# A change to a kernel

A Trainium2 kernel in raw Bass for eight cores. Each change is traced through the code before it is run; then its result is given, and at the end why.

## The inputs

From the reference program:

~~~python
kernel_name = 'mk_conv_preact_d2_conv_nchw8_758457'
_drawn_inputs = setup_inputs
def setup_inputs(seed: int = 0):
    np.random.seed(seed)
    _w = jnp.asarray
    def _rec_inputs():
        import jax
        import jax.numpy as jnp
        _gk = jax.random.key(seed)
        x = 1.508e-05 + 1 * jax.random.normal(jax.random.fold_in(_gk, 1), (8, 8, 1024, 1024), jnp.float32)
        return x
    x = _rec_inputs()
    def _L0_conv_setup():
        import jax, jax.numpy as jnp
        from jax import lax
        import numpy as np
        K = 13
        SIGMA = 6.0
        C = 8
        PAD = K // 2
        def _scipy_gaussian_kernel_2d(kernel_size: int, sigma: float) -> np.ndarray:
            radius = int(4.0 * sigma + 0.5)
            x = np.arange(-radius, radius + 1, dtype=np.float64)
            g1d = np.exp(-0.5 / (sigma * sigma) * x * x)
            g1d /= g1d.sum()
            delta = np.zeros(kernel_size, dtype=np.float64)
            delta[kernel_size // 2] = 1.0
            padded = np.pad(delta, radius, mode='symmetric')
            k1d = np.convolve(padded, g1d, mode='valid')
            k2d = np.outer(k1d, k1d)
            return k2d.astype(np.float32)
        key = jax.random.key(seed)
        x = jax.random.normal(key, (8, C, 1024, 1024), dtype=jnp.float32)
        k2d = _scipy_gaussian_kernel_2d(K, SIGMA)
        w = jnp.tile(jnp.asarray(k2d)[None, None], (C, 1, 1, 1))
        return {'x': x, 'w': w}
    _L0_conv_all = _L0_conv_setup()
    _L0_conv_in = {k: v for k, v in _L0_conv_all.items() if k in ('w', )}
    del _L0_conv_all
    def _L1_conv_setup():
        import jax, jax.numpy as jnp
        import numpy as np
        from jax import lax
        TEMPERATURE = 1.0
        def binarize(w, temperature=TEMPERATURE):
            replace = jnp.clip(w, -1.0, 1.0)
            mean = jnp.mean(jnp.abs(w), axis=(-1, -2, -3), keepdims=True)
            binary = jnp.sign(jnp.clip(w / max(temperature, 0.0), -1.0, 1.0))
            return (lax.stop_gradient(binary - replace) + replace) * mean
        key = jax.random.key(seed)
        k1, k2, k3 = jax.random.split(key, 3)
        x = jax.random.normal(k1, (16, 8, 1024, 1024), dtype=jnp.float32)
        weight = jax.random.normal(k2, (8, 8, 3, 3), dtype=jnp.float32)
        bias = jax.random.normal(k3, (8,), dtype=jnp.float32)
        return {'x': x, 'weight': weight, 'bias': bias}
    _L1_conv_all = _L1_conv_setup()
    _L1_conv_in = {k: v for k, v in _L1_conv_all.items() if k in ('weight', 'bias', )}
    del _L1_conv_all
    return {
        "x": x,
        "L0_conv_w": _L0_conv_in["w"],
        "L1_conv_weight": _L1_conv_in["weight"],
        "L1_conv_bias": _L1_conv_in["bias"],
    }
def setup_inputs(seed=0):
    import zlib
    import numpy as np
    out = dict(_drawn_inputs(seed))
    spreads = {}
    factors = {'L0_conv_w': 24.349}
    for name, (base, spread) in spreads.items():
        noise = np.random.default_rng([zlib.crc32(name.encode()), seed]).standard_normal(out[name].shape)
        drawn = base * np.exp(spread * noise) if base else spread * noise
        out[name] = jnp.asarray(drawn.astype(out[name].dtype))
    for name, factor in factors.items():
        out[name] = (out[name] * factor).astype(out[name].dtype)
    return out
~~~

## The kernel

This version passes the check below. Parts that the changes do not touch are left out, as marked.

~~~python
CORES, C, H, W = 8, 8, 1024, 1024
NCH = C
GROUP_CH = 2
NG = NCH // GROUP_CH
P = 128
K0, PAD0 = 13, 6
RB, CB = 16, 8
A_OUT, J_OUT = H // RB, W // CB
J_IN = J_OUT + 2
CH = CB // 2
P_HALF = RB * CH
SUB = 2
PAIRS = A_OUT // SUB
A_IN = A_OUT + 1
PARTS = 3
MID, DOWN, UP = range(PARTS)
BLK_W = 3 * P
NB = 2 * BLK_W
TAP_SPLIT = (RB - PAD0) * CB
NW = PARTS * BLK_W
XCOLS = A_IN * J_IN
EDGE = (H * W - (A_IN - 2) * RB * (J_IN - 3) * CB) // P
P_T = 8
A_T = SUB * P_T
TILES = PAIRS // P_T
CHUNKS = NCH * TILES
GROUP_CHUNKS = GROUP_CH * TILES
STEPS = PARTS * TILES
PIECES = 2 * TILES
PIECE_ROWS = [A_T // 2 * n for n in range(PIECES)] + [A_IN]
PX = P_T * J_IN
PY = P_T * J_OUT
ROW_ORDER = (1, 0)
NBN = 16
UNIT_STEPS = (2,) * 13 + (3, 3)
WEIGHT_STEP = (8, 5)
RING = 6
LEAD = 4
Y_TILES = 3
SIGNS_CHUNK = CHUNKS - GROUP_CHUNKS
GSCALE = 16.0
WSCALE = 1024.0
EPS = 1e-5
WIN, STEP = 16, 14
NWIN = (H - WIN) // STEP + 1
UNITS = -(-NWIN // 2)
UN = 8
Y1_GAP = 17
FIRST_PIECES = ((slice(0, 1), slice(0, CB // 2)), (slice(0, 1), slice(CB // 2, CB)), (slice(1, 2), slice(0, CB)))
def build(nc, xb, edge, band, w0, centre, bias0, band1, band1_edge, w1, bias1, gmask, y1, y2):
    from contextlib import ExitStack
    from concourse import mybir
    F32, F16 = mybir.dt.float32, mybir.dt.float16
    ALU, ACT, AX = mybir.AluOpType, mybir.ActivationFunctionType, mybir.AxisListType
    def after(engine, signal, count):
        if count > 0:
            engine.wait_ge(signal, count)
    with ExitStack() as ctx:
        def sb(name, shape, dt=F32):
            return ctx.enter_context(nc.sbuf_tensor(name, shape, dt))
        def sem(name):
            return ctx.enter_context(nc.semaphore(name))
        acc = ctx.enter_context(nc.psum_tensor("acc", [P, 8, 512], F32))
        xs = [sb(f"x{s}", [P, XCOLS]) for s in range(3)]
        xv = [x[:].rearrange("p (a j) -> p a j", a=A_IN) for x in xs]
        mixed = sb("mixed", [P, 2 * PX])
        halves = sb("halves", [P, RING * 2 * PX], F16)
        hi = [halves[:, (2 * r) * PX:(2 * r + 1) * PX] for r in range(RING)]
        lo = [halves[:, (2 * r + 1) * PX:(2 * r + 2) * PX] for r in range(RING)]
        sides = sb("sides", [P, RING * PX], F16)
        side = [sides[:, r * PX:(r + 1) * PX] for r in range(RING)]
        half = [sb(f"half{s}", [P, PY]) for s in range(2)]
        square_buf = sb("square_buf", [P, 2 * PY], F16)
        yst = sb("yst", [P, Y_TILES * SUB * PY])
        bandf = sb("bandf", [P, NB])
        weights = [sb(f"weights{s}", [P, 2 * NW], F16) for s in range(2)]
        whi = [w[:, 0:NW] for w in weights]
        wlo = [w[:, NW:] for w in weights]
        both = [w[:].rearrange("p (h n) -> p h n", h=2) for w in weights]
        ctr = sb("ctr", [P, 2 * P])
        edge_buf = sb("edge_buf", [P, 2 * GROUP_CH * EDGE])
        edges = [edge_buf[:, s * GROUP_CH * EDGE:(s + 1) * GROUP_CH * EDGE] for s in range(2)]
        w0_first, w0_rest = [t.rearrange("p (c k) -> p c k", k=K0 * K0) for t in (
            half[0][:, 0:GROUP_CH * K0 * K0], yst[:, 0:(NCH - GROUP_CH) * K0 * K0])]
        xbn = sb("xbn", [P, (2 * NBN + 1) * 6])
        mv, wmax, bias_c = sb("mv", [P, 2]), sb("wmax", [P, C]), sb("bias_c", [P, NCH])
        average = sb("average", [P, P])
        act_gate = sb("act_gate", [P, 1])
        vpart, dev, var, root, rroot, twice, rsig, sigma, total = [
            sb(n, [P, 1]) for n in ("vpart", "dev", "var", "root", "rroot", "twice", "rsig", "sigma",
                                    "total")]
        mean, unmean = [sb(n, [P, NG]) for n in ("mean", "unmean")]
        gain = [sb(f"gain{s}", [P, 1]) for s in range(2)]
        wgain = [sb(f"wgain{s}", [P, 1]) for s in range(2)]
        unscale, level, unlevel = [sb(n, [P, NCH]) for n in ("unscale", "level", "unlevel")]
        ysum, ysq = sb("ysum", [P, SUB * CHUNKS]), sb("ysq", [P, SUB * CHUNKS])
        UC = 2 * W
        JP = J_OUT + 2
        yin = [xs[2 * (s // 4)][:, (s % 4) * UC:(s % 4 + 1) * UC] for s in range(UN)]
        u_parts = [xs[1][:, s * 2 * CB * JP:(s + 1) * 2 * CB * JP].bitcast(F16)
                   .rearrange("p (w h c j) -> p w h c j", w=2, h=2, c=CB) for s in range(4)]
        u_nrm = [halves[:, s * 2 * UC:(s + 1) * 2 * UC].bitcast(F32) for s in range(2)]
        yout = [yst[:, s * UC:(s + 1) * UC] for s in range(3)] + [mixed[:, 0:UC]]
        NB1 = 3 * P
        b1f, pos = [xs[2][:, n * NB1:(n + 1) * NB1] for n in range(2)]
        NE1 = 3 * 2 * C
        edge1, edge_pos = [sb(n, [P, NE1]) for n in ("edge1", "edge_pos")]
        sign = sb("sign", [P, NB1], F16)
        w1s = sb("w1s", [P, C * 9])
        wabs, oscale, bias_p = sb("wabs", [P, 1]), sb("oscale", [P, 1]), sb("bias_p", [P, 1])
# ... lines 111 to 130 left out
        hi_ready, lo_ready = sem("hi_ready"), sem("lo_ready")
        side_ready = [sem(f"side_ready{r}") for r in range(RING)]
        part_done, half_ready, rows_ready, squared = (
            sem("part_done"), sem("half_ready"), sem("rows_ready"), sem("squared"))
# ... lines 135 to 143 left out
        stored = [sem(f"stored{s}") for s in range(4)]
        def part_rows(t):
            return t.rearrange("p (a j) -> p a j", j=J_IN)
        def part_source(n, part):
            if part == DOWN:
                return part_rows(mixed[:, n % 2 * PX:(n % 2 + 1) * PX])
            return x_rows(n, 1 if part == MID else 0)
        def x_rows(n, d):
            a = A_T * (n % TILES) + d
            return xv[n // TILES % 3][:, a:a + SUB * (P_T - 1) + 1:SUB, :]
        def y_rows(n, i):
            s = n % Y_TILES
            tile = yst[:, s * SUB * PY:(s + 1) * SUB * PY].rearrange("p (a j) -> p a j", j=J_OUT)
            return tile[:, i::SUB, :]
        def half_rows(n):
            return half[n % 2][:].rearrange("p (a j) -> p a j", j=J_OUT)
        def sums(part):
            return acc[:, 2 * part:2 * part + 2, :].rearrange("p b (a j) -> p (b a) j", j=J_OUT)
        mean_of_all, var_of_all = acc[:, 2 * PARTS, 0:1], acc[:, 2 * PARTS + 1, 0:1]
        mean_sums = acc[:, 2 * PARTS, 0:2 * NCH]
        def piece_of(k, n):
            return piece_loaded[k % 3][n], 16 * (k // 3 + 1)
        def tile_stored(n):
            return y_stored[n % Y_TILES], 16 * (n // Y_TILES + 1)
        def windows(u):
            return range(min(2, NWIN - 2 * u))
        def unit_added(u):
            return added[u % UN], u // UN + 1
        def unit_stored(u):
            twice = (u % 4 == 0) + (u == UNITS - 1)
            return stored[u % 4], 16 * (u // 4 + 1 + twice)
        block = ctx.enter_context(nc.Block())
        @block.sync
        def _(sp):
            def load_piece(k, n):
                cols = slice(PIECE_ROWS[n] * J_IN, PIECE_ROWS[n + 1] * J_IN)
                sp.dma_start(xs[k % 3][:, cols], xb[k, :, cols]).then_inc(piece_loaded[k % 3][n], 16)
            def load_w0(dst, k0, k1, loaded):
                sp.dma_start(dst, w0[k0:k1].partition_broadcast(P)).then_inc(loaded, 16)
            def load_band(k):
                after(sp, wlo_ready, k)
                sp.dma_start(bandf[:], band[k]).then_inc(band_loaded, 16)
            def load_edge(g):
                sp.dma_start(edges[g % 2], edge[g]).then_inc(edge_loaded[g % 2], 16)
            def stack_side(m):
                r = m % RING
                sp.wait_ge(hi_ready, m + 1)
                sp.dma_start(side[r][0:P_HALF], hi[r][0:P_HALF]).then_inc(side_ready[r], 16)
                sp.wait_ge(lo_ready, m + 1)
                sp.dma_start(side[r][P_HALF:P], lo[r][0:P_HALF]).then_inc(side_ready[r], 16)
            def store_tile(n):
                k, t = divmod(n, TILES)
                s, q = n % Y_TILES, RB * A_T * t
                tile = yst[:, s * SUB * PY:(s + 1) * SUB * PY]
                sp.wait_ge(rows_ready, SUB * (n + 1))
                rows = y1[k:k + 1, q:q + RB * A_T, :].rearrange("k (a r) w -> (k r) a w", r=RB)
                rows = rows.rearrange("r a (c j) -> r c a j", c=CB)
                rows = rows.rearrange("r c a j -> (r c) a j")
                sp.dma_start(rows, tile.rearrange("p (a j) -> p a j", a=A_T)).then_inc(y_stored[s], 16)
            def load_unit(u):
                s = u % UN
                if u >= UN:
                    sp.wait_ge(*unit_added(u - UN))
                for w in windows(u):
                    q = STEP * (2 * u + w)
                    sp.dma_start(yin[s][:, w * W:(w + 1) * W],
                                 y1[:, q:q + WIN, :].rearrange("c q w -> q c w")).then_inc(yin_loaded[s], 16)
            for n in range(PIECES):
                load_piece(0, n)
            load_edge(0)
            for n in range(PIECES):
                load_piece(1, n)
            load_w0(w0_first, 0, GROUP_CH, w0_first_loaded)
            load_band(0)
            sp.dma_start(ctr[:], centre).then_inc(const_loaded, 16)
            sp.dma_start(bias_c[:], bias0).then_inc(const_loaded, 16)
            load_w0(w0_rest, GROUP_CH, NCH, w0_rest_loaded)
            for n in range(PIECES - LEAD):
                load_piece(2, n)
            LEAD_U = UN
            FIRST_UNITS = range(PARTS * CHUNKS - LEAD, PARTS * CHUNKS)
            for m in range(-LEAD, PARTS * CHUNKS):
                ahead, part = divmod(m + LEAD, PARTS)
                k, t = divmod(ahead, TILES)
                if m % PARTS == UP and m >= PARTS:
                    store_tile(m // PARTS - 1)
                if m in FIRST_UNITS:
                    sp.wait_ge(*tile_stored(CHUNKS - TILES))
                    load_unit(FIRST_UNITS.index(m))
                if ahead < CHUNKS:
# ... lines 234 to 236 left out
                    if m == PARTS * SIGNS_CHUNK:
                        for dst, src in ((b1f, band1), (edge1[:], band1_edge), (w1s[:], w1), (bias_p[:], bias1),
                                         (mask[:], gmask)):
                            sp.dma_start(dst, src).then_inc(signs_loaded, 16)
                    if m == UP:
                        load_band(1)
                        load_edge(1)
                    if part in (MID, DOWN) and 1 <= ahead <= (NCH - 3) * TILES:
                        load_piece((ahead - 1) // TILES + 3, 2 * ((ahead - 1) % TILES) + part)
                    if t == 1 and part == UP and 1 <= k < NCH - 1:
                        load_band(k + 1)
                    g, first = divmod(ahead, GROUP_CHUNKS)
                    if first == 0 and part == UP and 1 <= g < NG - 1:
                        load_edge(g + 1)
            store_tile(CHUNKS - 1)
            sp.wait_ge(signs_ready, 1)
            for u in range(4, LEAD_U):
                load_unit(u)
            for n in range(CHUNKS - Y_TILES, CHUNKS):
                sp.wait_ge(*tile_stored(n))
            for u in range(LEAD_U, UNITS):
                load_unit(u)
            for s in range(4):
                sp.wait_ge(*unit_stored(UNITS - 4 + (s - UNITS) % 4))
        @block.gpsimd
        def _(pool):
            def mix(n, part):
                if part == DOWN:
                    k, t = divmod(n, TILES)
                    for i in range(2 * t, min(2 * t + 3, PIECES)):
                        pool.wait_ge(*piece_of(k, i))
                    after(pool, lo_ready, PARTS * (n - 2) + DOWN + 1)
                else:
                    pool.wait_ge(mixed_ready, 2 * n + 1)
                nc.gpsimd.tensor_tensor(part_source(n, part), x_rows(n, 2 if part == DOWN else 0), x_rows(n, 1),
                                        ALU.subtract).then_inc(mixed_ready, 1)
            nc.gpsimd.memset(average[:], 1.0 / P).then_inc(average_ready, 1)
            for n in range(CHUNKS):
                mix(n, DOWN)
                if n % GROUP_CHUNKS == 0:
                    pool.wait_ge(part_mean_ready, n // GROUP_CHUNKS + 1)
                mix(n, UP)
        @block.tensor
        def _(pe):
            def average_means(g):
                pe.wait_ge(part_mean_ready, g + 1)
                nc.tensor.matmul(mean_of_all, average[:], mv[:, 0:1], start=True, stop=True).then_inc(mean_summed, 1)
            def average_vars(g):
                pe.wait_ge(part_var_ready, g + 1)
                nc.tensor.matmul(var_of_all, average[:], vpart[:], start=True, stop=True).then_inc(var_summed, 1)
            pe.wait_ge(average_ready, 1)
            average_means(0)
            average_vars(0)
            for m in range(PARTS * CHUNKS):
                n, part = divmod(m, PARTS)
                k, r = n // TILES, m % RING
                g, tile = divmod(n, GROUP_CHUNKS)
                if g + 1 < NG and (tile, part) == (GROUP_CHUNKS - 3, UP):
                    average_means(g + 1)
                if g + 1 < NG and (tile, part) == (GROUP_CHUNKS - 2, DOWN):
                    average_vars(g + 1)
                if part == MID:
                    after(pe, half_ready, n)
                    pe.wait_ge(weights_ready, k + 1)
                else:
                    after(pe, rows_ready, SUB * (n - 1) + part)
                pe.wait_ge(lo_ready, m + 1)
                for wt, srcs in ((whi, (hi, lo)), (wlo, (hi,))):
                    for j in range(2):
                        for src in srcs:
                            for a in (0, 4):
                                w = part * BLK_W + j * P
                                nc.tensor.matmul(sums(part)[:, a:a + 4, :], wt[k % 2][:, w:w + P],
                                                 part_rows(src[r])[:, a:a + 4, j:j + J_OUT],
                                                 start=(j == 0 and wt is whi and src is hi), stop=False)
                pe.wait_ge(side_ready[r], 32 * (m // RING + 1))
                for wt in (whi, wlo):
                    for a in (0, 4):
                        w = part * BLK_W + 2 * P
                        mm = nc.tensor.matmul(sums(part)[:, a:a + 4, :], wt[k % 2][:, w:w + P],
                                              part_rows(side[r])[:, a:a + 4, 2:2 + J_OUT],
                                              start=False, stop=wt is wlo)
                mm.then_inc(part_done, 1)
            pe.wait_ge(signs_ready, 1)
            pe.wait_ge(half_ready, CHUNKS)
            pe.wait_ge(rows_ready, SUB * CHUNKS)
            pe.wait_ge(sums_ready, 1)
            nc.tensor.matmul(mean_sums, average[:], part_sums[:], start=True, stop=True).then_inc(sums_done, 1)
            def convolve(u, wins, halves=(0, 1), first_halves=False):
                for tap in (1, 0, 2):
                    wt = sign[:, tap * P:(tap + 1) * P]
                    if first_halves and tap != 1:
                        pe.wait_ge(first_split_ready, 1)
                    for win in wins:
                        for part in range(2):
                            src = u_parts[u % 4][:, win, part]
                            first, last = tap == 1 and part == 0, tap == 2 and part == 1
                            for half in halves:
                                if first_halves and tap == 1:
                                    pe.wait_ge((first_hi_ready, first_lo_ready)[part], half + 1)
                                out = acc[:, 4 * (u % 2) + 2 * win + half, :]
                                c0, c1 = 4 * half, 4 * half + 4
                                if tap == 0 and half == 0:
                                    nc.tensor.matmul(out[:, J_OUT:], wt, src[:, 0:3, 1:1 + J_OUT],
                                                     start=False, stop=False)
                                    mm = nc.tensor.matmul(out[:, 0:J_OUT], wt, src[:, CB - 1, 0:J_OUT],
                                                          start=False, stop=False)
                                elif tap == 2 and half == 1:
                                    nc.tensor.matmul(out[:, 0:3 * J_OUT], wt, src[:, 5:8, 1:1 + J_OUT],
                                                     start=False, stop=False)
                                    mm = nc.tensor.matmul(out[:, 3 * J_OUT:], wt, src[:, 0, 2:2 + J_OUT],
                                                          start=False, stop=last)
                                else:
                                    mm = nc.tensor.matmul(out, wt, src[:, c0 + tap - 1:c1 + tap - 1, 1:1 + J_OUT],
                                                          start=first, stop=last)
                return mm
            convolve(0, (0,), first_halves=True)
            pe.wait_ge(u_split_ready, 1)
            convolve(0, (1,)).then_inc(u_conv_done, 1)
            for u in range(1, UNITS):
                pe.wait_ge(u_split_ready, u + 1)
                if u >= 2:
                    pe.wait_ge(*unit_added(u - 2))
                if u + 1 < UNITS:
                    convolve(u, windows(u)).then_inc(u_conv_done, 1)
                else:
                    for half in range(2):
                        convolve(u, windows(u), (half,)).then_inc(u_conv_done, 1)
        @block.scalar
        def _(act):
            def take_root(g):
                act.wait_ge(var_ready, g + 1)
                nc.scalar.activation(root[:], var[:], ACT.Sqrt).then_inc(root_ready, 1)
            def centre(n):
                g = n // GROUP_CHUNKS
                act.wait_ge(mixed_ready, 2 * (n + 1))
                act.wait_ge(mean_ready, g + 1)
                src = part_source(n, MID)
                nc.scalar.activation(src, src, ACT.Identity, bias=unmean[:, g:g + 1]).then_inc(centred, 1)
            def high_part(m):
                n, part = divmod(m, PARTS)
                g = n // GROUP_CHUNKS
                if part == MID:
                    act.wait_ge(centred, n + 1)
                else:
                    act.wait_ge(mixed_ready, 2 * n + part)
                act.wait_ge(gain_ready, g + 1)
                after(act, part_done, m - RING + 1)
                nc.scalar.activation(part_rows(hi[m % RING]), part_source(n, part), ACT.Identity,
                                     scale=gain[g % 2][:]).then_inc(hi_ready, 1)
            def copy_half(n):
                k = n // TILES
                act.wait_ge(part_done, PARTS * n + MID + 1)
                after(act, rows_ready, SUB * (n - 1))
                nc.scalar.activation(half_rows(n), sums(MID), ACT.Identity, bias=level[:, k:k + 1],
                                     scale=unscale[:, k:k + 1]).then_inc(half_ready, 1)
            def square_rows(n, i):
                k, done = n // TILES, SUB * n + ROW_ORDER.index(i)
                junk = square_buf[:, done % 2 * PY:(done % 2 + 1) * PY].rearrange("p (a j) -> p a j", j=J_OUT)
                act.wait_ge(rows_ready, done + 1)
                after(act, squared, done - 1)
                nc.scalar.activation(junk, y_rows(n, i), ACT.Square, bias=unlevel[:, k:k + 1],
                                     accum_out=ysq[:, done:done + 1]).then_inc(squared, 1)
            def high_weights(k):
                act.wait_ge(wgain_ready, k + 1)
                act.wait_ge(centre_added, k + 1)
                after(act, part_done, STEPS * (k - 1))
                nc.scalar.activation(whi[k % 2][:, DOWN * BLK_W:], bandf[:], ACT.Identity,
                                     scale=wgain[k % 2][:]).then_inc(whi_ready, 1)
            act.wait_ge(act_gate_ready, 1)
# ... lines 407 to 415 left out
            for n in range(CHUNKS):
                k, t = divmod(n, TILES)
                g, tile = divmod(n, GROUP_CHUNKS)
                for part in range(PARTS):
                    m = PARTS * n + part
                    if part == DOWN:
                        copy_half(n)
                    if m + LEAD < PARTS * CHUNKS:
                        if (m + LEAD) % PARTS == MID:
                            centre((m + LEAD) // PARTS)
                        high_part(m + LEAD)
                    if k + 1 < NCH and m % STEPS == WEIGHT_STEP[(k + 1) % GROUP_CH] + 1:
                        high_weights(k + 1)
                    if part == MID and n >= 1:
                        square_rows(n - 1, 1)
                    if part == UP and n >= 1:
                        square_rows(n - 1, 0)
                    if part == DOWN and tile == GROUP_CHUNKS - 2 and g + 1 < NG:
                        take_root(g + 1)
            square_rows(CHUNKS - 1, 1)
            square_rows(CHUNKS - 1, 0)
            def split_unit(u):
# ... lines 438 to 440 left out
                if u == 2:
                    act.wait_ge(first_lo_ready, 3)
                else:
                    act.wait_ge(u_lo_ready, u - 2)
                nc.scalar.activation(u_nrm[u % 2][:, 0:nw * W], yin[v][:, 0:nw * W], ACT.Identity, bias=shift_n[:],
# ... lines 446 to 448 left out
                act.wait_ge(u_norm_ready, u - 1)
                nc.scalar.activation(u_parts[u % 4][:, 0:nw, 0, :, 1:1 + J_OUT],
                                     u_nrm[u % 2].rearrange("p (w c j) -> p w c j", w=2, c=CB)[:, 0:nw],
                                     ACT.Identity).then_inc(u_hi_ready, 1)
            def first_high(u, ws, cs, ready):
                dst = u_parts[u][:, ws, 0, cs, 1:1 + J_OUT]
                src = yin[u].rearrange("p (w c j) -> p w c j", c=CB, j=J_OUT)[:, ws, cs]
                nc.scalar.activation(dst, src, ACT.Identity, bias=shift_n[:], scale=gain_y[:]).then_inc(ready, 1)
            def window_borders(u, w, lows, ready):
                dst = u_parts[u][:, w]
                act.wait_ge(first_lo_ready, lows)
                nc.scalar.activation(dst[:, :, CB - 1, 0:1], dst[:, :, 0, 1:2], ACT.Identity)
                nc.scalar.activation(dst[:, :, 0, J_OUT + 1:J_OUT + 2],
                                     dst[:, :, CB - 1, J_OUT:J_OUT + 1], ACT.Identity).then_inc(ready, 1)
            def borders(u):
                dst = u_parts[u % 4][:, 0:len(windows(u))]
                act.wait_ge(u_lo_ready, u)
                nc.scalar.activation(dst[:, :, :, CB - 1, 0:1], dst[:, :, :, 0, 1:2], ACT.Identity)
                nc.scalar.activation(dst[:, :, :, 0, J_OUT + 1:J_OUT + 2],
                                     dst[:, :, :, CB - 1, J_OUT:J_OUT + 1], ACT.Identity).then_inc(u_split_ready, 1)
            def store_unit(u):
                act.wait_ge(*unit_added(u))
# ... lines 471 to 476 left out
                elif len(windows(u)) == 2:
                    act.dma_start(y2[q:q + 2 * STEP, :, :].rearrange("(w r) c e -> (r c) w e", w=2),
                                 out[C:P - C, :].rearrange("p (w e) -> p w e", w=2)).then_inc(stored[u % 4], 16)
                else:
                    for half in range(2):
                        cols = slice(half * W // 2, (half + 1) * W // 2)
                        act.wait_ge(added[u % UN], u // UN + 1 + half)
                        act.dma_start(y2[q:H, :, cols].rearrange("r c e -> (r c) e"),
# ... lines 485 to 492 left out
            act.wait_ge(yin_loaded[1], 32)
            first_high(1, slice(0, 2), slice(0, CB), u_hi_ready)
            window_borders(0, 1, 3, u_split_ready)
            for u in range(2, UNITS):
# ... lines 497 to 504 left out
        def _(dve):
            steps = [0]
            def link(ins):
                steps[0] += 1
                ins.then_inc(dve_step, 1)
                dve.wait_ge(dve_step, steps[0])
            def x_stats(g, start, stop):
                for unit in range(start, stop):
                    c, n = divmod(unit, NBN)
                    k = GROUP_CH * g + c
                    a0, a1 = 1 + 4 * n, min(1 + 4 * (n + 1), A_IN - 1)
                    for i in range(PIECES):
                        if (a0 if n else 0) <= PIECE_ROWS[i] < a1:
                            dve.wait_ge(*piece_of(k, i))
                    last = nc.vector.bn_stats(xbn[:, unit * 6:(unit + 1) * 6], xv[k % 3][:, a0:a1, 1:J_IN - 2])
                    if unit == GROUP_CH * NBN - 1:
                        link(last)
            def edge_stats(g):
                dve.wait_ge(edge_loaded[g % 2], 16 * (g // 2 + 1))
                nc.vector.bn_stats(xbn[:, 2 * NBN * 6:], edges[g % 2])
            def x_mean_parts(g):
                nc.vector.bn_aggr(mv[:], xbn[:]).then_inc(part_mean_ready, 1)
            def x_var_parts(g):
                dve.wait_ge(mean_summed, g + 1)
                link(nc.vector.tensor_tensor(dev[:], mean_of_all, mv[:, 0:1], ALU.subtract))
                nc.vector.tensor_scalar(vpart[:], dev[:], dev[:], mv[:, 1:2], ALU.mult,
                                        ALU.add).then_inc(part_var_ready, 1)
                nc.vector.tensor_scalar(unmean[:, g:g + 1], mean_of_all, -1.0, None, ALU.mult)
                nc.vector.tensor_scalar(mean[:, g:g + 1], mean_of_all, 1.0, None, ALU.mult).then_inc(mean_ready, 1)
                dve.wait_ge(mean_ready, g + 1)
            def x_gain(g):
                dve.wait_ge(var_summed, g + 1)
                nc.vector.tensor_scalar(var[:], var_of_all, 1.0, EPS, ALU.mult, ALU.add).then_inc(var_ready, 1)
                dve.wait_ge(root_ready, g + 1)
                link(nc.vector.reciprocal(rroot[:], root[:]))
                link(nc.vector.tensor_scalar(twice[:], var[:], rroot[:], root[:], ALU.mult, ALU.add))
                nc.vector.tensor_scalar(sigma[:], twice[:], 0.5, None, ALU.mult)
                link(nc.vector.reciprocal(rsig[:], twice[:]))
                nc.vector.tensor_scalar(gain[g % 2][:], rsig[:], 2.0 * GSCALE, None, ALU.mult).then_inc(gain_ready, 1)
                dve.wait_ge(gain_ready, g + 1)
            def largest_weight(src, k0, k1, loaded):
                dve.wait_ge(loaded, 16)
                nc.vector.tensor_reduce(wmax[:, k0:k1], src, AX.X, ALU.max,
                                        apply_absolute_value=True).then_inc(wmax_ready, 1)
            def weight_scale(k):
                g = k // GROUP_CH
                link(nc.vector.tensor_scalar(total[:], wmax[:, k:k + 1], sigma[:], 1.0 / WSCALE, ALU.add, ALU.mult))
                nc.vector.reciprocal(wgain[k % 2][:], total[:]).then_inc(wgain_ready, 1)
                nc.vector.tensor_scalar(level[:, k:k + 1], mean[:, g:g + 1], bias_c[:, k:k + 1], None, ALU.add)
                nc.vector.tensor_scalar(unscale[:, k:k + 1], total[:], 1.0 / GSCALE, None, ALU.mult)
                nc.vector.tensor_scalar(unlevel[:, k:k + 1], mean[:, g:g + 1], bias_c[:, k:k + 1], -1.0,
                                        ALU.add, ALU.mult)
                dve.wait_ge(wgain_ready, k + 1)
            def add_centre(k):
                dve.wait_ge(band_loaded, 16 * (k + 1))
                bands = bandf[:].rearrange("p (t b o) -> p t b o", t=2, b=3)
                taps = ctr[:].rearrange("p (b o) -> p b o", b=2)
                for part, cols in ((UP, slice(0, TAP_SPLIT)), (DOWN, slice(TAP_SPLIT, P))):
                    f = bands[:, part - DOWN, 0:2, cols]
                    last = nc.vector.scalar_tensor_tensor(out=f, in0=taps[:, :, cols], scalar=sigma[:], in1=f,
                                                          op0=ALU.mult, op1=ALU.add)
                last.then_inc(centre_added, 1)
            def low_weights(k):
                dve.wait_ge(whi_ready, k + 1)
                nc.vector.scalar_tensor_tensor(out=wlo[k % 2][:, DOWN * BLK_W:], in0=bandf[:], scalar=wgain[k % 2][:],
                                               in1=whi[k % 2][:, DOWN * BLK_W:], op0=ALU.mult,
                                               op1=ALU.subtract).then_inc(wlo_ready, 1)
            def mix_weights(k):
                dve.wait_ge(wlo_ready, k + 1)
                out, t1, t0 = [both[k % 2][:, :, i * BLK_W:(i + 1) * BLK_W] for i in (MID, DOWN, UP)]
                nc.vector.tensor_tensor(out, t0, t1, ALU.add).then_inc(weights_ready, 1)
            def low_half(m):
                n, part = divmod(m, PARTS)
                g = n // GROUP_CHUNKS
                dve.wait_ge(hi_ready, m + 1)
                nc.vector.scalar_tensor_tensor(out=part_rows(lo[m % RING]), in0=part_source(n, part),
                                               scalar=gain[g % 2][:], in1=part_rows(hi[m % RING]), op0=ALU.mult,
                                               op1=ALU.subtract).then_inc(lo_ready, 1)
            def finish_rows(n, i, part):
                k, done = n // TILES, SUB * n + ROW_ORDER.index(i)
                dve.wait_ge(half_ready, n + 1)
                dve.wait_ge(part_done, PARTS * n + part + 1)
                if part == DOWN and n >= Y_TILES:
                    dve.wait_ge(squared, SUB * (n - Y_TILES + 1))
                    dve.wait_ge(*tile_stored(n - Y_TILES))
                nc.vector.scalar_tensor_tensor(out=y_rows(n, i), in0=sums(part), scalar=unscale[:, k:k + 1],
                                               in1=half_rows(n), op0=ALU.mult, op1=ALU.add,
                                               accum_out=ysum[:, done:done + 1]).then_inc(rows_ready, 1)
            def prepare_signs():
                dve.wait_ge(signs_loaded, 16 * 5)
                for raw, plus in ((b1f, pos), (edge1[:], edge_pos[:])):
                    link(nc.vector.tensor_scalar(plus, raw, 0.0, None, ALU.is_gt))
                    link(nc.vector.tensor_scalar(raw, raw, 0.0, None, ALU.is_lt))
                nc.vector.tensor_tensor(edge_pos[:], edge_pos[:], edge1[:], ALU.subtract)
                link(nc.vector.tensor_tensor(sign[:], pos, b1f, ALU.subtract))
                rows = sign[:].rearrange("p (t r c) -> p t r c", t=3, r=WIN)[:, :, 0:WIN:WIN - 1, :]
                nc.vector.tensor_tensor(rows, rows, edge_pos[:].rearrange("p (t r c) -> p t r c", t=3, r=2), ALU.add)
                link(nc.vector.tensor_reduce(wabs[:], w1s[:], AX.X, ALU.add, apply_absolute_value=True))
                nc.vector.tensor_scalar(oscale[:], wabs[:], 1.0 / (C * 9 * GSCALE), None, ALU.mult).then_inc(signs_ready, 1)
            def own_group():
                for c in range(GROUP_CH):
                    nc.vector.tensor_scalar(own[:, c::GROUP_CH], mask[:], float(P) / (GROUP_CH * H * W), None, ALU.mult)
                link(nc.vector.tensor_tensor(sel[:], mean[:], mask[:], ALU.mult))
                link(nc.vector.tensor_reduce(mean_x[:], sel[:], AX.X, ALU.add))
                link(nc.vector.tensor_tensor(mean_x[:], mean_x[:], bias_p[:], ALU.add))
            def tables():
                dve.wait_ge(rows_ready, SUB * CHUNKS)
                link(nc.vector.tensor_reduce(part_sums[:, 0:NCH], ysum[:].rearrange("p (k t) -> p k t", k=NCH), AX.X,
                                             ALU.add))
                link(nc.vector.scalar_tensor_tensor(out=part_sums[:, 0:NCH], in0=unlevel[:], scalar=float(A_OUT * J_OUT),
                                                    in1=part_sums[:, 0:NCH], op0=ALU.mult, op1=ALU.add))
                dve.wait_ge(squared, SUB * CHUNKS)
# ... lines 617 to 619 left out
                for half in range(2):
                    cols = slice(half * NCH, (half + 1) * NCH)
                    last = nc.vector.tensor_tensor(own_sums[:, cols], mean_sums[:, cols], own[:], ALU.mult)
                link(last)
# ... lines 624 to 636 left out
            def low_windows(u, ws, cs, ready):
                src = u_nrm[u % 2].rearrange("p (w c j) -> p w c j", w=2, c=CB)[:, ws, cs]
                dst = u_parts[u % 4]
                nc.vector.tensor_tensor(dst[:, ws, 1, cs, 1:1 + J_OUT], src, dst[:, ws, 0, cs, 1:1 + J_OUT],
                                        ALU.subtract).then_inc(ready, 1)
            def normalise_windows(u, ws):
                cols = slice(ws.start * W, ws.stop * W)
                link(nc.vector.tensor_scalar(u_nrm[u][:, cols], yin[u][:, cols], gain_y[:], shift_n[:],
                                             ALU.mult, ALU.add))
            def u_low_half(u):
                dve.wait_ge(u_hi_ready, u)
                low_windows(u, slice(0, len(windows(u))), slice(0, CB), u_lo_ready)
            def add_banks(u, b0, b1):
                cols = slice(b0 * W // 2, b1 * W // 2)
                bank = 4 * (u % 2)
                nc.vector.scalar_tensor_tensor(
                    out=yout[u % 4][:, cols], in0=acc[:, bank + b0:bank + b1, :].rearrange("p b e -> p (b e)"),
                    scalar=oscale[:], in1=yin[u % UN][:, cols], op0=ALU.mult, op1=ALU.add).then_inc(added[u % UN], 1)
# ... lines 655 to 674 left out
            for n in range(CHUNKS):
                k, t = divmod(n, TILES)
                g, tile = divmod(n, GROUP_CHUNKS)
                for part in range(PARTS):
                    m = PARTS * n + part
                    if part == MID and n >= 1:
                        finish_rows(n - 1, 0, UP)
                    if part == UP:
# ... lines 683 to 685 left out
                    if g + 1 < NG:
                        step = PARTS * tile + part
                        if step < len(UNIT_STEPS):
                            if step == PARTS * TILES - 1:
                                edge_stats(g + 1)
                            x_stats(g + 1, sum(UNIT_STEPS[:step]), sum(UNIT_STEPS[:step + 1]))
# ... lines 692 to 717 left out
            dve.wait_ge(yin_loaded[1], 32)
            normalise_windows(1, slice(0, 2))
            u_low_half(1)
            for n in range(CHUNKS - Y_TILES, CHUNKS):
                dve.wait_ge(*tile_stored(n))
            for u in range(UNITS):
# ... lines 724 to 728 left out
                if u + 1 < UNITS:
                    add_banks(u, 0, 4)
                else:
                    add_banks(u, 0, 1)
                    dve.wait_ge(u_conv_done, u + 2)
                    add_banks(u, 1, 2)
def layouts(x, w0, w1, bias):
    import numpy as np
    xp = np.pad(x, ((0, 0), (0, 0), (PAD0, PAD0), (PAD0, PAD0)), mode="reflect")
    full = np.zeros((CORES, C, A_IN * RB, J_IN * CB), x.dtype)
    full[:, :, :H + 2 * PAD0, :W + 2 * PAD0] = xp
    blocks = full.reshape(CORES * NCH, A_IN, RB, J_IN, 2, CH).transpose(0, 4, 2, 5, 1, 3)
    r0, r1, c0, c1 = RB, RB * (A_IN - 1), CB, CB * (J_IN - 2)
    y0, y1, x0, x1 = PAD0, PAD0 + H, PAD0, PAD0 + W
    rest = [xp[:, :, y0:r0, x0:x1], xp[:, :, r1:y1, x0:x1], xp[:, :, r0:r1, x0:c0], xp[:, :, r0:r1, c1:x1]]
    rest = np.concatenate([r.reshape(CORES * NCH, -1) for r in rest], axis=1)
    edge = rest.reshape(CORES * NG, GROUP_CH, P, EDGE).transpose(0, 2, 1, 3)
    half, r, c4, part, bj, ro, co = np.meshgrid(*[np.arange(n) for n in (2, RB, CH, 2, 3, RB, CB)], indexing="ij")
    dy = np.where(part == DOWN - 1, RB + r - ro, r - ro)
    dx = np.where(bj < 2, CB * bj + CH * half, 2 * CB) + c4 - co
    dy, dx = dy.reshape(P, NB), dx.reshape(P, NB)
    ok = (dy >= 0) & (dy < K0) & (dx >= 0) & (dx < K0)
    band = np.zeros((C,) + ok.shape, w0.dtype)
    band[:, ok] = w0[:, 0][:, dy[ok], dx[ok]]
    centre = ((dy == PAD0) & (dx == PAD0)).reshape(P, 2, 3, P)[:, :, 0:2].any(axis=1)
    centre = centre.reshape(P, 2 * P).astype(np.float32)
    ri, ci, tap, ro, co = np.meshgrid(*[np.arange(n) for n in (WIN, C, 3, WIN, C)], indexing="ij")
    dy = ri - ro + 1
    ok = (dy >= 0) & (dy < 3)
    band1 = np.zeros(ok.shape, w1.dtype)
    band1[ok] = w1[co[ok], ci[ok], dy[ok], tap[ok]]
    band1_edge = np.zeros((WIN, C, 3, 2, C), w1.dtype)
    band1_edge[0, :, :, 0] = w1[:, :, 0].transpose(1, 2, 0)
    band1_edge[WIN - 1, :, :, 1] = w1[:, :, 2].transpose(1, 2, 0)
    gmask = (np.arange(NG)[None, :] == (np.arange(P) % C // GROUP_CH)[:, None]).astype(np.float32)
    return {
        "xb": blocks.reshape(CORES, NCH, P, XCOLS), "edge": edge.reshape(CORES, NG, P, GROUP_CH * EDGE),
        "band": band, "w0": w0.reshape(C, K0 * K0), "centre": centre,
        "bias0": np.tile(bias, (P, 1)), "band1": band1.reshape(P, 3 * P), "band1_edge": band1_edge.reshape(P, 3 * 2 * C),
        "w1": np.tile(w1.reshape(C, C * 9), (WIN, 1)), "bias1": np.tile(bias.reshape(C, 1), (WIN, 1)),
        "gmask": gmask,
    }
def kernel(x, L0_conv_w, L1_conv_weight, L1_conv_bias):
    import numpy as np
    import concourse.bacc as bacc
    from concourse import mybir
    from concourse.bass_utils import run_bass_kernel_spmd
    nc = bacc.Bacc("TRN2", target_bir_lowering=False, num_devices=CORES)
    laid = layouts(np.asarray(x), np.asarray(L0_conv_w), np.asarray(L1_conv_weight), np.asarray(L1_conv_bias))
    split = ("xb", "edge")
    in_maps, args = [{} for _ in range(CORES)], []
    for name, a in laid.items():
        for core in range(CORES):
            in_maps[core]["in_" + name] = np.ascontiguousarray(a[core] if name in split else a)
        one = in_maps[0]["in_" + name]
        args.append(nc.dram_tensor("in_" + name, one.shape, mybir.dt.from_np(one.dtype), kind="ExternalInput").ap())
    F32 = mybir.dt.float32
    y1 = nc.dram_tensor("y1", (C, H + Y1_GAP, W), F32, kind="Internal").ap()
    y2 = nc.dram_tensor("y2", (H, C, W), F32, kind="ExternalOutput").ap()
    build(nc, *args, y1, y2)
    r = run_bass_kernel_spmd(nc, in_maps, core_ids=list(range(CORES)))
    out = np.stack([np.asarray(r.results[core]["y2"]) for core in range(CORES)]).reshape(CORES, H, C, CB, J_OUT)
    return np.ascontiguousarray(out.transpose(0, 2, 1, 4, 3)).reshape(CORES, C, H, W)
~~~

## The check

Each version is built for the chip and then run in the instruction-level simulator with its race detector on. The run must end, and the outputs must be finite and agree with the reference within bounds. A version can fail by a data race, a semaphore race, a deadlock, NaN or inf, wrong values, a read of memory that it has not written, or a refusal by the build. The simulator fills memory that was never written with NaN and refuses most reads of bytes that still belong to an earlier tile.

## Change 1, to the kernel above

~~~diff
--- before.py
+++ after.py
@@ -67,8 +67,10 @@
         halves = sb("halves", [P, RING * 2 * PX], F16)
         hi = [halves[:, (2 * r) * PX:(2 * r + 1) * PX] for r in range(RING)]
         lo = [halves[:, (2 * r + 1) * PX:(2 * r + 2) * PX] for r in range(RING)]
-        sides = sb("sides", [P, RING * PX], F16)
-        side = [sides[:, r * PX:(r + 1) * PX] for r in range(RING)]
+        PS = 4 * J_IN
+        sides = sb("sides", [P, RING * (PX + PS)], F16)
+        side_lo = [sides[:, r * (PX + PS):r * (PX + PS) + PX] for r in range(RING)]
+        side_hi = [sides[:, r * (PX + PS) + PX:(r + 1) * (PX + PS)] for r in range(RING)]
         half = [sb(f"half{s}", [P, PY]) for s in range(2)]
         square_buf = sb("square_buf", [P, 2 * PY], F16)
         yst = sb("yst", [P, Y_TILES * SUB * PY])
@@ -188,9 +190,9 @@
             def stack_side(m):
                 r = m % RING
                 sp.wait_ge(hi_ready, m + 1)
-                sp.dma_start(side[r][0:P_HALF], hi[r][0:P_HALF]).then_inc(side_ready[r], 16)
+                sp.dma_start(side_hi[r][P_HALF:P], hi[r][0:P_HALF, PX - PS:]).then_inc(side_ready[r], 16)
                 sp.wait_ge(lo_ready, m + 1)
-                sp.dma_start(side[r][P_HALF:P], lo[r][0:P_HALF]).then_inc(side_ready[r], 16)
+                sp.dma_start(side_lo[r][P_HALF:P], lo[r][0:P_HALF]).then_inc(side_ready[r], 16)
             def store_tile(n):
                 k, t = divmod(n, TILES)
                 s, q = n % Y_TILES, RB * A_T * t
@@ -284,6 +286,35 @@
             def average_vars(g):
                 pe.wait_ge(part_var_ready, g + 1)
                 nc.tensor.matmul(var_of_all, average[:], vpart[:], start=True, stop=True).then_inc(var_summed, 1)
+            def full_blocks(m, starts, stops):
+                n, part = divmod(m, PARTS)
+                k, r = n // TILES, m % RING
+                for wt, srcs in ((whi, (hi, lo)), (wlo, (hi,))):
+                    for j in range(2):
+                        for src in srcs:
+                            for a in (0, 4):
+                                w = part * BLK_W + j * P
+                                mm = nc.tensor.matmul(sums(part)[:, a:a + 4, :], wt[k % 2][:, w:w + P],
+                                                      part_rows(src[r])[:, a:a + 4, j:j + J_OUT],
+                                                      start=starts and j == 0 and wt is whi and src is hi,
+                                                      stop=stops and wt is wlo and j == 1)
+                return mm
+            def half_blocks(m, starts, stops):
+                n, part = divmod(m, PARTS)
+                k, r = n // TILES, m % RING
+                w = part * BLK_W + 2 * P
+                top, low = slice(0, P_HALF), slice(P_HALF, P)
+                pe.wait_ge(side_ready[r], 32 * (m // RING + 1))
+                for wt, low_src, a in ((whi, side_lo, 0), (whi, side_lo, 4), (wlo, side_hi, 0)):
+                    b = 4 - a
+                    nc.tensor.matmul(sums(part)[:, a:a + 4, :], wt[k % 2][top, w:w + P],
+                                     part_rows(hi[r])[top, a:a + 4, 2:2 + J_OUT],
+                                     start=starts and wt is whi and a == 0, stop=stops and wt is wlo)
+                    rows = part_rows(low_src[r])
+                    mm = nc.tensor.matmul(sums(part)[:, b:b + 4, :], wt[k % 2][low, w:w + P],
+                                          rows[low, b - (8 - rows.shape[1]):b + 4 - (8 - rows.shape[1]), 2:2 + J_OUT],
+                                          start=starts and wt is whi and a == 0, stop=stops and wt is wlo)
+                return mm
             pe.wait_ge(average_ready, 1)
             average_means(0)
             average_vars(0)
@@ -301,21 +332,12 @@
                 else:
                     after(pe, rows_ready, SUB * (n - 1) + part)
                 pe.wait_ge(lo_ready, m + 1)
-                for wt, srcs in ((whi, (hi, lo)), (wlo, (hi,))):
-                    for j in range(2):
-                        for src in srcs:
-                            for a in (0, 4):
-                                w = part * BLK_W + j * P
-                                nc.tensor.matmul(sums(part)[:, a:a + 4, :], wt[k % 2][:, w:w + P],
-                                                 part_rows(src[r])[:, a:a + 4, j:j + J_OUT],
-                                                 start=(j == 0 and wt is whi and src is hi), stop=False)
-                pe.wait_ge(side_ready[r], 32 * (m // RING + 1))
-                for wt in (whi, wlo):
-                    for a in (0, 4):
-                        w = part * BLK_W + 2 * P
-                        mm = nc.tensor.matmul(sums(part)[:, a:a + 4, :], wt[k % 2][:, w:w + P],
-                                              part_rows(side[r])[:, a:a + 4, 2:2 + J_OUT],
-                                              start=False, stop=wt is wlo)
+                if m % 2 == 0:
+                    full_blocks(m, True, False)
+                    mm = half_blocks(m, False, True)
+                else:
+                    half_blocks(m, True, False)
+                    mm = full_blocks(m, False, True)
                 mm.then_inc(part_done, 1)
             pe.wait_ge(signs_ready, 1)
             pe.wait_ge(half_ready, CHUNKS)
@@ -773,7 +795,7 @@
     import concourse.bacc as bacc
     from concourse import mybir
     from concourse.bass_utils import run_bass_kernel_spmd
-    nc = bacc.Bacc("TRN2", target_bir_lowering=False, num_devices=CORES)
+    nc = bacc.Bacc("TRN2", target_bir_lowering=False, num_devices=CORES, dynamic_dma_scratch_size=8192)
     laid = layouts(np.asarray(x), np.asarray(L0_conv_w), np.asarray(L1_conv_weight), np.asarray(L1_conv_bias))
     split = ("xb", "edge")
     in_maps, args = [{} for _ in range(CORES)], []
~~~

### Trace

1. The diff, hunk by hunk.
 - Allocation: `sides` grows from `RING * PX` to `RING * (PX + PS)` fp16 columns. `side[r]` becomes `side_lo[r]` (PX wide) and `side_hi[r]` (PS wide).
 - `stack_side`: two SP copies, now both into partitions 64..127, still 16 each on `side_ready[r]`.
 - PE helpers: `full_blocks` holds the old K=128 matmuls; `half_blocks` holds K=64 matmuls into banks 2*part and 2*part+1.
 - PE loop: even m runs full then half, odd m runs half then full; `part_done` is attached to the last `mm`.
 - `Bacc(...)` gains `dynamic_dma_scratch_size=8192`.

2. Allocation sizes. J_IN = 130, PX = 1040, PS = 520, RING = 6. The slot stride is 1560 columns: slot 0 is 0..1039 and 1040..1559, and slot 5 ends at 9360 = 6*1560. Slots neither overlap nor overrun. Growth is 6*520*2 = 6240 bytes per partition.
 The large printed buffers: xs 101400, mixed 8320, halves 24960, old sides 12480, half 8192, square_buf 4096, yst 24576, bandf 3072, weights 9216, ctr 1024, edge_buf 3056. These make 200392. Adding xbn 792, average 512, ysum and ysq 512, the edge1 pair 384, sign 768, w1s 288 gives 203648, plus a few hundred bytes of small tiles. With the growth this is about 210 KB.
 The Trainium skill puts usable space at about 208 KiB (212992 bytes) after a 16 KiB descriptor scratch. Tiles in lines 111 to 130 are not shown, so the exact total cannot be formed. Halving the scratch returns 8192 bytes against 6240 spent, so the new layout has more slack than the old one.

3. Does the smaller scratch starve a DMA? That scratch is the descriptor ring of DMAs issued from GpSimd. All printed DMAs are `sp.dma_start` or `act.dma_start`, which do not use it; the printed Pool block issues none. Nothing printed consumes it.

4. `stack_side` data. The first copy reads `hi[r][0:P_HALF, PX - PS:]`, 64 partitions by columns 520..1039, which are rows 4..7 of the 8 by 130 tile. It lands in `side_hi[r][P_HALF:P]`, 64 by 520. The second moves the whole `lo[r][0:64]` into `side_lo[r][64:128]`, 64 by 1040. Shapes and dtype match. Partitions 0..63 of `sides` are now never written. Does anything printed read them? `half_blocks` indexes `rows[low, ...]`, low = 64..127, so not there.

5. Slot reuse. For m = 6, r = 0, the copy waits `hi_ready` 7. `high_part(6)` waits `part_done` 6 - 6 + 1 = 1, so step 0's matmuls have finished reading side slot 0 and hi slot 0. For m = 95, r = 5, the same chain needs `part_done` 90, covering m = 89, the prior user. PE waits `32 * (m // RING + 1)`: 32 for m = 0, 64 for m = 6, 512 for m = 95. Both copies must be complete to reach it, because the next pair on that semaphore cannot start before this step's `part_done`. Two DMAs sharing a semaphore are therefore awaited only by their joint full total.

6. Half-block arithmetic. The columns w..w+127 are bj = 2. In `layouts`, `dx = np.where(bj < 2, ..., 2 * CB) + c4 - co` ignores `half` there, so weight partitions 64..127 duplicate 0..63. `centre` touches only `[0:2]` and leaves this block alone.
 Bank 0 (rows 0..3): whi·hi from the first top, whi·lo from the second low (a = 4, b = 0), wlo·hi from the third top.
 Bank 1 (rows 4..7): whi·lo from the first low (b = 4), whi·hi from the second top, wlo·hi from the third low using `side_hi`.
 Index check: for `side_lo`, shape[1] = 8, so the slice is b..b+4. For `side_hi`, shape[1] = 4, so with b = 4 it is 4-4..8-4 = 0..4, holding original rows 4..7. The column window 2..129 fits 130. The old wlo·lo term disappears; it is a product of two fp16 residuals, about 2^-22 relative, and the full blocks already omit it.

7. Accumulation flags. Even m: `full_blocks(m, True, False)` starts each bank once, at j = 0, whi, hi; half never starts and stops each bank at wlo. Odd m: half starts top into bank 0 and low into bank 1 at a = 0, while a = 4 accumulates crosswise with start False. Neither bank has its bits cleared a second time. Every output has M = 128, so all quadrants are set. Full then accumulates, and its stop is on wlo, j = 1, for both banks.

8. Waits around the moved PE code. `half_ready`, `rows_ready`, `weights_ready` and `lo_ready` remain ahead of both branches. Odd m = 1 now meets `side_ready[1]` before its full blocks. Could that be a cycle? The copies need only hi and lo of m = 1, which do not depend on PE finishing m = 1; `part_done` already depended on the same semaphore. The reorder delays PE but adds no new dependency to the signalled result.

9. Direct top reads of `hi[r]`. The `lo_ready` m+1 wait implies `high_part(m)` completed, since `low_half` waits `hi_ready`. Reuse is held by `part_done`, now on the last low matmul for even m or the last full one for odd m. The skill says matmuls complete in program order even across row tiles, so this increment covers the earlier top reads. The later `u_nrm` alias in `halves` follows `tables`' `rows_ready` total of 64, after every `part_done`; parts of `tables` are left out.

10. Operand legality. Stationary and moving start at the same partition, 0 or 64, K = 64, N = 4*128 = 512, one bank each. A start at 64 is a legal row tile.

11. Row-tile collision in PSUM. The bank sequence within one half is top 0, low 1, top 1, low 0, top 0, low 1. Adjacent top and low pairs always use different banks, which is what `b = 4 - a` gives. But low into bank 1 is followed by top into bank 1 with no wait. The skill warns that different row tiles must not write one bank at the same time. The second top must queue behind the first top in its own row group, which started about 4 ns before the first low. The remaining overlap is therefore a short tail rather than whole streams. The printed code contains no wait closing that tail, so it stays an open risk on the chip. The matmuls are nevertheless one engine's in-order stream with in-order completion, and whether the check treats row tiles as unordered is not shown.

12. Names. No printed line still uses `side`. The hidden lines 234 to 236 presumably call the unchanged `stack_side(m)`; they cannot be judged.

13. Weighing. Indices, start flags, slot reuse, semaphore totals and numerical content all close. The riskiest new access is the pair of row tiles that revisit one bank, top after low. It is covered by PE program order and the alternation `b = 4 - a`, though not by a wait. A PSUM conflict report is the main alternative. The forecast is that the version passes.

Verdict before the run: it passes the check (chance of passing: 73 in 100).

### Result

The version failed with a data race.

~~~text
PsumBankConflict: PSUM bank conflict (core 0): PE WRITE(acc) and the earlier PE WRITE(acc) both use PSUM bank 1, partitions 0-31, and nothing orders them: the earlier instruction is PE instruction #16 and engine PE is only synchronized with PE instructions through #2. PSUM collision: two Tensor Engine matmuls from different row tiles (stationary operands at SBUF partitions 64 and 0, tiling mode 64x128) write the same PSUM bank quadrant (partitions 0-127 and 0-127) without ordering. The PE array runs different row tiles of one tiling mode concurrently; on trn2 this is NRT error 1004 (PSUM_COLLISION) at 4 or more fp32 columns per matmul and silently wrong sums at 1-2 columns.
Prior Instruction I-950 :  PE Matmult out=[dt.float32@acc_set+512:[[4096, 128], [1, 512]]] in=[dt.float16@sides_set+599562:[[9360, 64], [130, 4], [1, 128]], dt.float16@weights0_set+147712:[[2304, 64], [1, 128]]] start_tensor_calc=False stop_tensor_calc=False tile_size=(64, 128) tile_position=(64, 0) 
Current Instruction I-951 :  PE Matmult out=[dt.float32@acc_set+512:[[4096, 128], [1, 512]]] in=[dt.float16@halves_set+522:[[12480, 64], [130, 4], [1, 128]], dt.float16@weights0_set+256:[[2304, 64], [1, 128]]] start_tensor_calc=False stop_tensor_calc=False tile_size=(64, 128) tile_position=(0, 0) 
~~~

## Trying a fix

Step 11 found it. PE #16 (I-950) is the first low matmul, tile (64, 0), `side_lo` into bank 1; I-951 is the second top matmul, tile (0, 0), `hi` into bank 1. PE is synchronized only through #2. Each row tile needs its own bank, making a wait unnecessary.

~~~diff
--- before.py
+++ after.py
@@ -306,13 +306,14 @@
                 top, low = slice(0, P_HALF), slice(P_HALF, P)
                 pe.wait_ge(side_ready[r], 32 * (m // RING + 1))
-                for wt, low_src, a in ((whi, side_lo, 0), (whi, side_lo, 4), (wlo, side_hi, 0)):
-                    b = 4 - a
-                    nc.tensor.matmul(sums(part)[:, a:a + 4, :], wt[k % 2][top, w:w + P],
-                                     part_rows(hi[r])[top, a:a + 4, 2:2 + J_OUT],
-                                     start=starts and wt is whi and a == 0, stop=stops and wt is wlo)
+                for wt, top_src, low_src in ((whi, hi, side_hi), (whi, lo, side_lo), (wlo, hi, side_hi)):
+                    first = wt is whi and top_src is hi
+                    nc.tensor.matmul(sums(part)[:, 0:4, :], wt[k % 2][top, w:w + P],
+                                     part_rows(top_src[r])[top, 0:4, 2:2 + J_OUT],
+                                     start=starts and first, stop=stops and wt is wlo)
                     rows = part_rows(low_src[r])
-                    mm = nc.tensor.matmul(sums(part)[:, b:b + 4, :], wt[k % 2][low, w:w + P],
-                                          rows[low, b - (8 - rows.shape[1]):b + 4 - (8 - rows.shape[1]), 2:2 + J_OUT],
-                                          start=starts and wt is whi and a == 0, stop=stops and wt is wlo)
+                    end = rows.shape[1]
+                    mm = nc.tensor.matmul(sums(part)[:, 4:8, :], wt[k % 2][low, w:w + P],
+                                          rows[low, end - 4:end, 2:2 + J_OUT],
+                                          start=starts and first, stop=stops and wt is wlo)
                 return mm
             pe.wait_ge(average_ready, 1)
~~~

Top tiles now write only bank 2*part and low tiles only bank 2*part + 1, in every step, so no pair shares a bank. Each bank still receives whi·hi, whi·lo and wlo·hi once and starts once. The new read of `lo[r]` follows `lo_ready`, and `part_done` guards its reuse. Space and counts are unchanged. What remains is how the check treats full matmuls after row tiles, and one increment on a low tile covering earlier top ones. Chance of passing: 86 in 100.

The patched version passed the check.

The run confirms that with each row tile confined to its own bank the check passes; the patched version was not run on a chip. A bank of its own for each row tile is one cure and not a need: a wait between the two writers of a shared bank would also satisfy the rule. The patch cures the fault without a wait, keeps the change's K=64 matmuls on two row tiles and gives up nothing of it. One leftover to mend: `side_lo` is still PX wide and the second copy in `stack_side` still moves all of `lo[r][0:P_HALF]`, though only rows 4..7 are read now.

## Why change 1 failed

The deciding rule is in the Trainium skill (PSUM): different row tiles can run at the same time, must not access one PSUM bank at the same time, and software must order them. Before the change each bj = 2 matmul used all 128 partitions of `side[r]`, so these lines had no separate row tiles and PE program order was enough. On a chip the failing version is at risk: the skill measured error 1004 at 4 or more fp32 columns per matmul, and these write 512.

The trace in hindsight. Step 11 went wrong. It listed "top 0, low 1, top 1, low 0" and then said that "Adjacent top and low pairs always use different banks", alalthough the second and third entries of its own list share bank 1. Its full list has the same fault once more: the fourth and fifth entries, low 0 and then top 0, share bank 0. Only the top and low matmuls of one loop pass use different banks. It saw this, called the overlap "a short tail" and "an open risk", and then set in-order completion against it. In-order completion does not prevent overlap, and a short overlap is still a collision.

Asking which wait separates low into bank 1 from top into bank 1 shows the fault before any run. Step 13 then wrongly counted program order and the alternation `b = 4 - a` as cover; that alternation is what sends both row tiles to one bank. The indices and flags in steps 6 and 7 recount correctly, but they decide the values and say nothing of which tiles may run together. The patched version forms the same products with no alternation: `lo[r]` already holds rows 0..3 on partitions 0..63 for top.

To carry over. When a change splits matmuls into row tiles, here at SBUF partitions 0 and 64, list the row tile, the PSUM bank and the output's 32-partition quadrants of every matmul in issue order. Where two row tiles of one tiling mode write the same bank and quadrant, require something that orders the writes, such as a wait. Program order and in-order completion on TensorE do not separate them.
